# A change to a kernel

A Trainium2 kernel in raw Bass. Each change is traced through the code before it is run; then its result is given, and at the end why.

## The inputs

From the reference program:

~~~python
kernel_name = 'mk_metaformer_d2_conv_nchw256_r2_0f2673'
~~~

The reference program's inputs, by name, type and shape:

~~~text
x: float32 [2, 128, 48, 48]
L0_conv_qkv_w: float32 [384]
L0_conv_qkv_b: float32 [384]
L0_conv_out_w: float32 [128, 128]
L0_conv_pos_table: float32 [225, 8]
L0_ffn_router_w: float32 [8, 128]
L0_ffn_w1: float32 [8, 128, 128]
L0_ffn_b1: float32 [8, 128]
L0_ffn_w2: float32 [8, 128, 128]
L0_ffn_b2: float32 [8, 128]
L1_conv_W1: float32 [1, 1, 9, 1, 1]
L1_conv_W2: float32 [32, 1, 9, 9]
L1_conv_conv1_w: float32 [32, 128]
L1_conv_conv1_b: float32 [32]
L1_conv_conv2_w: float32 [128, 32]
L1_conv_conv2_b: float32 [128]
L1_conv_gn1_g: float32 [32]
L1_conv_gn1_b: float32 [32]
L1_conv_gnm_g: float32 [32]
L1_conv_gnm_b: float32 [32]
L1_conv_gn2_g: float32 [128]
L1_conv_gn2_b: float32 [128]
L1_ffn_gate_w: float32 [128, 16]
L1_ffn_gate_b: float32 [16]
L1_ffn_w1: float32 [16, 128, 256]
L1_ffn_w2: float32 [16, 128, 256]
L1_ffn_w3: float32 [16, 256, 128]
~~~

## The kernel

This version passes the check below. Parts that the changes do not touch are left out, as marked.

~~~python
import concourse.bass as bass
from concourse import mybir
from contextlib import ExitStack
def metaformer_program(nc, x_tok, params, consts, pos_bias, out_wT, conv1_wT, conv2_wT, w2_rows, w1_conv,
                       router_wT, gate_wT, gate_b, moe0_w1, moe0_w2, moe0_b1, moe0_b2, moe1_w12, moe1_w3, out):
    fp32 = mybir.dt.float32
    i32 = mybir.dt.int32
    ALU = mybir.AluOpType
    ACT = mybir.ActivationFunctionType
    AX = mybir.AxisListType.X
    ds = bass.ds
    P = 128
    NB = 2
    IMG = 48
    NT = IMG * IMG
    TT = NT // P
    HEADS, HD, WS, WK = 8, 16, 4, 8
# ... lines 18 to 22 left out
    GRID = NW + 1
    GROW = GRID * Q
    TG = 3
    NG = TT // TG
    EX = (8, 16)
    RING = 4
    GW = 1
    BITS = 4
    J = -(-((2 * NT + (P - 1) * EX[1]) // P) // RING) * RING
    WORDS = J // RING
# ... lines 33 to 39 stand in the diff
    HALF = NT // 4 // 2
    KX, KA = 9, 3
    names = {}
    ctx = ExitStack()
    with ctx:
        def sb(name, shape, dt=fp32):
            return ctx.enter_context(nc.sbuf_tensor(name, shape, dt))
        def S(name):
            if name not in names:
                names[name] = ctx.enter_context(nc.semaphore(name))
            return names[name]
        banks = [ctx.enter_context(nc.psum_tensor(f"bank{i}", [P, 512], fp32)) for i in range(8)]
        xs_dram = [nc.dram_tensor(f"sorted_x{b}", (J * P, P), fp32).ap() for b in range(NB)]
        ys_dram = [nc.dram_tensor(f"sorted_y{b}", (J * P, P), fp32).ap() for b in range(NB)]
        xv_dram = [nc.dram_tensor(f"windows{b}", (GRID * GROW, P), fp32).ap() for b in range(NB)]
        comb_dram = [nc.dram_tensor(f"combine{b}", (NG * ROWS, P), fp32).ap() for b in range(NB)]
        XT = [sb(f"residual{b}", [P, TT, P]) for b in range(NB)]
        TN = [sb(f"normed{b}", [P, TT, P]) for b in range(NB)]
        QY = [sb(f"qy{b}", [P, NT]) for b in range(NB)]
        big = sb("padded_or_w12", [P, EX[1] * 512 + 4 * RING * P])
        KG = [big[:, b * GRID * GROW:(b + 1) * GRID * GROW].rearrange("p (y n) -> p y n", n=GROW) for b in range(NB)]
        W = HW_ * KEYS
        o = NB * GRID * GROW
# ... lines 63 to 65 left out
        W12 = big[:, 0:EX[1] * 512].rearrange("p (e h) -> p e h", h=512)
        W3 = sb("w3", [P, EX[1], 2, P])
        n = EX[0] * P
        moe0 = sb("moe0_or_conv1", [P, 2 * n])
        W1E, W2E = (moe0[:, k * n:(k + 1) * n].rearrange("p (e c) -> p e c", c=P) for k in range(2))
        B1C = sb("moe0_b1", [P, EX[0]])
        B2D = sb("moe0_b2", [ROWS, DG])
        CM = [sb(f"chan_major{b}", [P, NT]) for b in range(NB)]
        o = 2 * HALF
        HC = [sb("conv_mid", [P, 2, HALF]), moe0[:, 0:o].rearrange("p (h n) -> p h n", n=HALF)]
# ... lines 76 to 82 stand in the diff
        PTB = gath[:, 8 * W:12 * W]
        PTS = [PTB[:, 2 * h * W:2 * (h + 1) * W].rearrange("p (n w m) -> p n w m", w=2, m=P) for h in range(2)]
        OS = [att2[:, (2 + h) * W:(3 + h) * W].rearrange("p (a h w q) -> p a h w q", a=2, h=2, q=Q) for h in range(2)]
        TOEP = sb("toeplitz", [P, KA * KX, P])
        CON = sb("consts", [P, 5 * P + HEADS // 2 + 2 + 32 + 7 * 32 + EMAX + J + TT + RING])
        IDN, TRI, ONE, G2, G8 = (CON[:, k * P:(k + 1) * P] for k in range(5))
# ... lines 89 to 106 left out
        RW = [sb("router_w", [P, EX[0]]), sb("gate_w", [P, EX[1]])]
        GB = sb("gate_b", [P, EX[1]])
        MXS = sb("score_max", [P, 2, HW_])
        RSM = sb("prob_sum", [P, 2, HW_])
        RRC = sb("prob_rsum", [P, 2, HW_])
        STT = [sb(f"ln_stats{b}", [P, TT, 6]) for b in range(NB)]
        LNV = sb("ln_values", [P, 6, TT])
        RT = sb("route", [P, 6, EMAX * TT])
        RS = sb("route_small", [P, 8, EMAX])
        RV = sb("route_rows", [P, 4, TT])
# ... lines 117 to 123 stand in the diff
        def carve(n, width):
            nonlocal o
            views = [att2[:, o + k * width:o + (k + 1) * width] for k in range(n)]
            o += n * width
            return views
        XTS, SG, HID = carve(2, P), carve(2, 256), carve(4, 256)
# ... lines 130 to 132 left out
        CMT = [a.rearrange("p (g n) -> p g n", n=P) for a in carve(NB, NG * P)]
        CMS = carve(1, 2 * P)[0]
        o = EX[1] * 512
        HB = [big[:, o + k * DG:o + (k + 1) * DG] for k in range(DRING)]
        XG, YG = ([big[:, o + (2 * k + h) * RING * P:o + (2 * k + h + 1) * RING * P].rearrange("p (r c) -> p r c", c=P)
                   for h in range(2)] for k in range(2))
        XS, YS = ([g[h][:, r, :] for h in range(2) for r in range(RING)] for g in (XG, YG))
        ZER = sb("zeros", [P, 512])
        GST = sb("gn_stats", [P, 6, 6])
        GVB = [sb(f"gn_values{b}", [P, 12]) for b in range(NB)]
        def of_step(a, wy, hf):
            return a[:, :].rearrange("p (r w h q) -> p r w h q", w=HW_, h=2, q=Q)[:, wy, :, hf, :]
        def attend(step, n):
            def at(k):
                b, s = divmod(n - k, STEPS)
                return (n - k, b, s // 2) if 0 <= b < NB else None
            step(n % 2, at)
        block = ctx.enter_context(nc.Block())
        def groups(kind, *where):
            return [(kind, *where, g) for g in range(NG)]
        def spread(first, last, pieces):
            marks = {}
            for n, *some in pieces:
                marks.setdefault(n, []).extend(some)
            assert all(first <= n < last for n in marks)
            for n in range(first, last):
                yield ("D", n)
                yield from marks.get(n, ())
        def every(start, step, pieces):
            return [(start + int(k * step), piece) for k, piece in enumerate(pieces)]
        def taps(b, first, last):
            return [("XT", b, m, min(m + 3, last)) for m in range(first, last, 3)]
# ... lines 165 to 183 stand in the diff
                  *routing(1, 0), *taps(1, 24, 36), ("RC", 1, 0), ("RE", 1, 0), *taps(1, 36, 54), ("RS", 0),
                  ("GN", "XM", 1), ("GS", "XM", 1), ("GQ", "XM", 1), ("XMH", 1), *[("XU", 1, n) for n in range(8)],
                  ("GN", "XU", 1), ("GS", "XU", 1), ("GQ", "XU", 1), *groups("XUH", 1), *groups("XZ", 1),
                  *routing(1, 1), ("RC", 1, 1), ("RE", 1, 1), ("RS", 1),
                  *[("M", b) for b in range(NB)], *[("F", b) for b in range(NB)]]
        group_no = {ph: k for k, ph in enumerate(ph for ph in order if ph[0] in ("LNA", "YA", "RT", "XG", "XZ"))}
        lns = [ph[1:] for ph in order if ph[0] == "LN"]
        gns = [ph[1:] for ph in order if ph[0] == "GN"]
        normed_by = {"LNA": ("LNA",), "XG": ("XL",), "RT": ("LR",)}
# ... lines 193 to 196 left out
        def t_wait_all_read(eng, *ph):
            last = [group_no[(*ph, g)] for g in range(NG)]
# ... lines 199 to 202 left out
        def normed_group(pe, *ph):
            kind, *where, b, g = ph
            pe.wait_ge(S("ln_done"), lns.index((*normed_by[kind], *where, b)) * NG + g + 1)
            pe_group(pe, group_no[ph], [TN[b][:, g * TG + k, :] for k in range(TG)])
# ... lines 207 to 215 left out
        HBANK, YBANK, LBANK, XBANK = (2, 3), (4, 5), (7, 2), 6
        def gn_cols(ph):
            name, b = ph
            return banks[{"XC": C1, "XM": TAP, "XU": UP}[name][b][0]][:, DG:DG + 2]
# ... lines 220 to 224 left out
        def gather_part(t):
            return t // TG if t < TT - 1 else NG
        def run(**phases):
            for name, *where in order:
                if name in phases:
                    phases[name](*where)
        def tile_groups(eng, b, step, lag, experts=True):
            E = EX[1]
# ... lines 233 to 236 left out
            def group(q, h, w, first=False, last=False):
# ... lines 238 to 241 left out
                for r in range(RING if not last else lag):
                    def expert(k):
                        slot = r - k
                        bits = word["now"] if slot >= 0 else word["before"]
                        shift = BITS * (slot % RING)
# ... lines 247 to 261 left out
        def _(sp):
            for b in range(NB):
                sp.dma_start(XT[b][:, :, :], x_tok[b]).then_inc(S(f"x_in{b}"), 16)
# ... lines 265 to 273 left out
            sp.dma_start(W2E[:, :, :], moe0_w2).then_inc(S("moe0_in"), 16)
            sp.dma_start(B1C[:, :], moe0_b1).then_inc(S("moe0_in"), 16)
            sp.dma_start(B2D[:, :], moe0_b2).then_inc(S("moe0_in"), 16)
# ... lines 277 to 279 left out
            def windows_out(b):
                sp.wait_ge(S("ln_done"), (lns.index(("LNA", b)) + 1) * NG)
                two = grid(b)[0:NW].rearrange("(g two) x n c -> two g x n c", two=2)
                tn = TN[b][:, :, :].rearrange("p (g k) c -> p k g c", k=TG)
                for k, half, x0, p0, p1 in ((0, 0, 0, 0, P), (1, 0, 8, 0, P // 2), (1, 1, 0, P // 2, P), (2, 1, 4, 0, P)):
                    dst = two[half][:, x0:x0 + (p1 - p0) // Q].rearrange("g x n c -> (x n) g c")
                    sp.dma_start(dst, tn[p0:p1, k]).then_inc(S(f"window_rows{b}"), 16)
            def window_edges(b):
# ... lines 288 to 293 left out
                rows = xv_dram[b].rearrange("(y x a f) c -> y a x (f c)", y=GRID, x=GRID, a=WS)
                for a in range(WS):
                    sp.dma_start(rows[NW][a], rows[NW - 1][WS - 1]).then_inc(S(f"window_bottom{b}"), 16)
            def values(n):
                b, s = divmod(n, STEPS)
                row, hf = divmod(s, 2)
# ... lines 300 to 311 left out
                v = xs_dram[b].rearrange("(n r p) c -> n p r c", p=P, r=RING)
                for n in range(J // RING):
                    sp.dma_start(v[n], ZER[:, :].rearrange("p (r c) -> p r c", c=P)).then_inc(S(f"sorted_zero{b}"), 16)
            def combine_rows(b):
                sp.wait_ge(S("comb_out"), b + 1)
                sp.dma_start(comb_dram[b][0:P, :], CMS[:, 0:P]).then_inc(S(f"comb_stored{b}"), 16)
# ... lines 318 to 329 stand in the diff
                def load(q, h, b=b):
                    xs = xs_dram[b].rearrange("(q r p) c -> q p r c", p=P, r=RING)
                    if not isinstance(q, int) or q >= 2:
                        sp.wait_ge(S("x_transposed"), RING * (q - 1) + b * J)
                    elif b:
                        sp.wait_ge(S("x_transposed"), b * J)
                    sp.dma_start(XG[h], xs[ds(q, 1)].rearrange("o p r c -> p (o r) c")).then_inc(S(f"xs_in{h}"), 16)
# ... lines 337 to 356 left out
            for b in range(NB):
                windows_out(b)
            for b in range(NB):
                window_edges(b)
            for n in range(NB * STEPS):
                values(n)
            sp.wait_ge(S("attn_y"), NB * NW)
            sp.wait_ge(S("scores"), NB * STEPS)
# ... lines 365 to 375 stand in the diff
            moe(0)
            moe(1)
            for b in range(NB):
                for g in range(NG):
                    sp.wait_ge(S("out_ready"), b * NG + g + 1)
                    sp.dma_start(out[b, :, g * TG:(g + 1) * TG, :], XT[b][:, g * TG:(g + 1) * TG, :]).then_inc(S("out_stored"), 16)
            sp.wait_ge(S("out_stored"), 16 * NB * NG)
        @block.gpsimd
        def _(pool):
# ... lines 385 to 389 left out
            for a in range(KA):
                for r in range(4):
                    nc.gpsimd.tensor_tensor(TOEP[:, a * KX:(a + 1) * KX, 32 * r:32 * r + 32], I32.unsqueeze(1).broadcast_to([P, KX, 32]),
                                            W2R[:, 4 * a - r + 3, :].unsqueeze(2).broadcast_to([P, KX, 32]), ALU.mult)
            nc.gpsimd.tensor_scalar(BAND[:, :], DJ[:, 0:32], W1C[:, 1:2], None, ALU.mult).then_inc(S("band"), 1)
            for j in range(1, 7):
                nc.gpsimd.tensor_scalar(BND[:, :], DJ[:, 32 * j:32 * j + 32], W1C[:, j + 1:j + 2], None, ALU.mult).then_inc(S("band"), 1)
                pool.wait_ge(S("band"), 2 * j)
                nc.gpsimd.tensor_tensor(BAND[:, :], BAND[:, :], BND[:, :], ALU.add).then_inc(S("band"), 1)
                pool.wait_ge(S("band"), 2 * j + 1)
            for r in range(4):
                blk = TOEP[32 * r:32 * r + 32, KX + KX // 2, 32 * r:32 * r + 32]
                nc.gpsimd.tensor_tensor(blk, blk, BAND[32 * r:32 * r + 32, :], ALU.add).then_inc(S("toeplitz"), 1)
                pool.wait_ge(S("toeplitz"), r + 1)
            def queries(n, b, row):
                if n % STEPS == 0:
                    pool.wait_ge(S("q_ready"), NG * (b + 1))
# ... lines 407 to 409 left out
                nc.gpsimd.tensor_tensor(out_, of_step(QY[b], row, n % 2).unsqueeze(2).broadcast_to([P, HW_, HEADS // 2, Q]),
                                        HM.unsqueeze(1).unsqueeze(3).broadcast_to([P, HW_, HEADS // 2, Q]),
                                        ALU.mult).then_inc(S("qbd"), 1)
            def shift(n):
# ... lines 414 to 416 left out
                nc.gpsimd.tensor_tensor(sb_, sb_, MXS[:, hf, :].unsqueeze(2).broadcast_to([P, HW_, KEYS]), ALU.subtract).then_inc(S("shifted"), 1)
            def norm(n):
# ... lines 419 to 424 left out
                nc.gpsimd.tensor_tensor(pn, pe_, RRC[:, hf, :].unsqueeze(2).broadcast_to([P, HW_, KEYS]), ALU.mult).then_inc(S("probs"), 1)
            def att(hf, at):
# ... lines 427 to 432 left out
                    shift(at(0)[0])
                if at(-2):
                    queries(*at(-2))
            def add_normed(*ph):
                *ln, g = ph
# ... lines 438 to 453 stand in the diff
                pool.wait_ge(S(f"sorted_zero{b}"), 16 * (J // RING))
                for t in range(TT):
                    for k in range(2):
                        nc.gpsimd.indirect_dma_start(xs_dram[b], bass.IndirectOffsetOnAxis(ap=POS[b][:, k, t:t + 1], axis=0),
                                                     TN[b][:, t, :], None).then_inc(S(f"scattered{b}"), 16)
            def gather(b):
# ... lines 460 to 466 stand in the diff
                    for k in range(2):
# ... lines 468 to 474 stand in the diff
                hf = n % 2
                if n == 0:
                    for k in range(NB):
                        t_wait_all_read(pe, "LNA", k)
                pe.wait_ge(S("edge"), b + 1)
# ... lines 480 to 517 left out
            def att(hf, at):
# ... lines 519 to 528 left out
            def attended(b, g):
                if g == 0:
                    pe.wait_ge(S("attn_y"), NB * NW)
                pe_group(pe, group_no[("YA", b, g)], [QY[b][:, (g * TG + k) * P:(g * TG + k + 1) * P] for k in range(TG)])
            def route_a(l, b, g):
                E = EX[l]
# ... lines 535 to 539 left out
                def logits(g):
                    t_wait_read(pe, group_no[("RT", l, b, g)])
                    for t in range(g * TG, (g + 1) * TG):
                        ins = nc.tensor.matmul(banks[LBANK[l]][:, t * E:(t + 1) * E], CM[b][:, t * P:(t + 1) * P], RW[l][:, :], start=True, stop=True)
                    return ins
                normed_group(pe, "RT", l, b, g)
                if g:
                    logits(g - 1)
                if g == NG - 1:
                    logits(g).then_inc(S("logits"), 1)
            def comb_rows(b):
# ... lines 551 to 557 stand in the diff
                def hid(n):
                    b, m = divmod(n, NG * EX[0])
                    g, e = divmod(m, EX[0])
                    if n == 0:
                        pe.wait_ge(S("moe0_in"), 64)
                    if e == 0:
                        t_wait_read(pe, group_no[("RT", 0, b, g)])
                    if n >= 2:
                        pe.wait_ge(S("gelu"), n - 1)
                    nc.tensor.matmul(banks[HBANK[n % 2]][:, 0:DG], W1E[:, e, :], CM[b][:, g * DG:(g + 1) * DG],
                                     start=True, stop=True).then_inc(S("h_full"), 1)
# ... lines 569 to 586 stand in the diff
                    ym(n - DLAG)
            def route_b(b):
                E = EX[1]
                pe.wait_ge(S("chosen"), b + 1)
                nc.tensor.matmul(banks[6][:, 0:TT * E], TRI, RT[:, 5, 0:TT * E], start=True, stop=True)
                nc.tensor.matmul(banks[7][:, 0:TT * E], ONE, RT[:, 5, 0:TT * E], start=True, stop=True).then_inc(S("prefix"), 1)
            def moe(b):
                if b == 0:
                    pe.wait_ge(S("moe1_in"), 32)
                    for k in range(NB):
                        t_wait_all_read(pe, "RT", 1, k)
# ... lines 598 to 639 left out
            def conv1(b):
                t_wait_all_read(pe, "XG", b)
                if b == 0:
                    pe.wait_ge(S("comb_out"), NB)
                else:
                    pe.wait_ge(S("gelu"), DN)
# ... lines 646 to 648 left out
                        ins = nc.tensor.matmul(banks[C1[b][hh]][32 * r:32 * r + 32, 0:HALF], C1W[:, :],
                                               xin[:, hh * NW * NW // 2:(hh + 1) * NW * NW // 2, r, :], start=True, stop=True)
                ins.then_inc(S("conv1"), 1)
            def taps(b, first, last):
                if first == 0:
                    pe.wait_ge(S("hp_ready"), b + 1)
# ... lines 655 to 661 stand in the diff
                    ins = nc.tensor.matmul(banks[TAP[b][hh]][:, 0:HALF], TOEP[:, n, :],
                                           HP[b][:, hh * NW // 2 + a:hh * NW // 2 + a + NW // 2, kx:kx + IMG],
                                           start=(n == 0), stop=(n == KA * KX - 1))
                if last == 2 * KA * KX:
                    ins.then_inc(S("conv2"), 1)
            def conv2(b, n):
                k = len(UP[b])
                r, hh = divmod(n, 2)
# ... lines 670 to 677 left out
            def conv_sum(b, g):
                pe.wait_ge(S("z3_ready"), b * NG + g + 1)
                pe_group(pe, group_no[("XZ", b, g)], [QY[b][:, (g * TG + k) * P:(g * TG + k + 1) * P] for k in range(TG)])
            run(LNA=lambda *w: normed_group(pe, "LNA", *w), A=lambda n: attend(att, n), YA=attended, RT=route_a, RX=comb_rows, D=dense, RS=route_b, M=moe,
                XG=lambda *w: normed_group(pe, "XG", *w), XC=conv1, XT=taps, GS=group_stats, XU=conv2, XZ=conv_sum)
        @block.scalar
        def _(act):
# ... lines 685 to 687 left out
            def evac(dst, *ph):
                n, g = group_no[ph], ph[-1]
                t_wait_full(act, n)
                t_read(nc.scalar.activation(dst[:, g * TG * P:(g + 1) * TG * P], banks[n % 2][:, 0:TG * P], ACT.Copy), n)
            def lna(b, g):
# ... lines 693 to 696 left out
                src = banks[n % 2][:, 0:TG * P]
                nc.scalar.activation(QY[b][:, g * TG * P:(g + 1) * TG * P], src, ACT.Identity, bias=QS[:, 1:2], scale=QS[:, 0:1]).then_inc(S("q_ready"), 1)
# ... lines 699 to 727 left out
            def att(hf, at):
# ... lines 729 to 734 left out
                if hf == 0 and at(8):
                    y_out(*at(8)[1:])
            def logit_exp(l, b):
                act.wait_ge(S("logit_shift"), l * NB + b + 1)
                nc.scalar.activation(RT[:, 1, 0:TT * EX[l]], RT[:, 0, 0:TT * EX[l]], ACT.Exp).then_inc(S("logit_exp"), 1)
            def dense(n):
# ... lines 741 to 747 stand in the diff
                def xt(j, r):
                    act.wait_ge(S("x_transposed"), j + 1 + b * J)
                    if not isinstance(j, int) or b or j >= RING:
                        act.wait_ge(S("h_full1"), j + 1 - RING + b * J)
                    nc.scalar.activation(XTS[r][:, :], banks[r % 2][:, 0:P], ACT.Copy).then_inc(S("xt_out"), 1)
                def nonlin(j, r):
# ... lines 754 to 761 left out
                def step(j, r, h, expert, load):
                    ok = lambda k: not isinstance(j, int) or 0 <= j - k < J
                    if ok(0):
                        xt(j, r)
# ... lines 766 to 771 left out
                gv, n = GVB[b], gns.index((name, b))
                act.wait_ge(S("gn_var"), n + 1)
                nc.scalar.activation(gv[:, 6:7], gv[:, 5:6], ACT.Sqrt).then_inc(S("gn_std"), 1)
            def gn_coef(name, b):
                act.wait_ge(S("gn_coef"), gns.index((name, b)) + 1)
                return {"bias": GVB[b][:, 8:9], "scale": GVB[b][:, 7:8]}
# ... lines 778 to 784 stand in the diff
                norm = gn_coef("XC", b)
                act.wait_ge(S("pad_zero"), b + 1)
                for hh in range(2):
                    ins = nc.scalar.activation(HP[b][:, 1 + hh * NW // 2:1 + (hh + 1) * NW // 2, 4:4 + IMG],
                                               HC[b][:, hh, :].rearrange("p (a x) -> p a x", x=IMG), ACT.Identity, **norm)
                ins.then_inc(S("hp_ready"), 1)
            def conv_mid(b):
                norm = gn_coef("XM", b)
# ... lines 793 to 795 left out
            def conv2(b, n):
                cm = CM[b][:, :].rearrange("p (n y x) -> p n y x", y=WS, x=WS)
                r, hh = divmod(n, 2)
# ... lines 799 to 802 left out
            def conv_out(b, g):
                norm = gn_coef("XU", b)
                cols = slice(g * DG, (g + 1) * DG)
                nc.scalar.activation(QY[b][:, cols], CM[b][:, cols], ACT.Relu, **norm).then_inc(S("z3_ready"), 1)
            def route_a(l, b, g):
                if l == 1:
                    act.wait_ge(S("z3_ready"), (b + 1) * NG)
                evac(CM[b], "RT", l, b, g)
            act.wait_ge(S("consts_in"), 64)
            run(SQ=sqrt_of, LNA=lna, A=lambda n: attend(att, n), RT=route_a, RE=logit_exp, D=dense, M=moe,
                XG=lambda b, g: evac(QY[b], "XG", b, g), XCE=conv1, GQ=gn_sqrt, XCH=conv_padded, XMH=conv_mid, XU=conv2, XUH=conv_out)
        @block.vector
        def _(dve):
# ... lines 816 to 820 left out
            tt, ts = nc.vector.tensor_tensor, nc.vector.tensor_scalar
            def tile_stats(b, g):
                for t in range(g * TG, (g + 1) * TG):
                    ins = nc.vector.bn_stats(STT[b][:, t, :], XT[b][:, t, :])
                if g == NG - 1:
                    link(ins)
            def layer_norm(*ph):
                b, eps = ph[-1], 1e-5 if ph[0] == "LR" else 1e-6
# ... lines 829 to 831 left out
                tt(LNV[:, 0, :], me, mo, ALU.add)
                tt(LNV[:, 1, :], me, mo, ALU.subtract)
                link(tt(LNV[:, 2, :], ve, vo, ALU.add))
                ts(LNV[:, 0, :], LNV[:, 0, :], 0.5, None, ALU.mult)
                link(tt(LNV[:, 1, :], LNV[:, 1, :], LNV[:, 1, :], ALU.mult))
                link(nc.vector.scalar_tensor_tensor(LNV[:, 3, :], LNV[:, 1, :], float(P // 4), LNV[:, 2, :], ALU.mult, ALU.add))
                ts(LNV[:, 3, :], LNV[:, 3, :], 1.0 / P, eps, ALU.mult, ALU.add).then_inc(S("ln_var"), 1)
                dve.wait_ge(S("ln_std"), lns.index(ph) + 1)
                if ph == ("LR", 0, b):
                    dve.wait_ge(S(f"window_rows{b}"), 64)
                link(nc.vector.reciprocal(LNV[:, 5, :], LNV[:, 4, :]))
                for t in range(TT):
                    ins = ts(TN[b][:, t, :], XT[b][:, t, :], LNV[:, 0, t:t + 1], LNV[:, 5, t:t + 1], ALU.subtract, ALU.mult)
                    if t % TG == TG - 1:
                        ins.then_inc(S("ln_done"), 1)
            def first_stats(b):
                dve.wait_ge(S(f"x_in{b}"), 16)
                if b == 0:
                    dve.wait_ge(S("consts_in"), 64)
                    ts(QS[:, 0:1], QW, HD ** -0.5, None, ALU.mult)
                    ts(QS[:, 1:2], QB, HD ** -0.5, None, ALU.mult).then_inc(S("q_scaled"), 1)
                    for a in range(2):
                        ins = ts(OWP[:, a, :], OWT[:, :], PAR[:, a:a + 1], None, ALU.mult)
                    link(ins)
                for g in range(NG):
                    tile_stats(b, g)
            def edges():
                for k in range(NB):
                    t_wait_all_read(dve, "LNA", k)
                    right = KG[k].rearrange("p y (x a e) -> p x y a e", a=WS, e=WS)
                    link(nc.vector.tensor_copy(right[:, NW, 0:NW], right[:, NW - 1, 0:NW, :, WS - 1:WS].broadcast_to([P, NW, WS, WS])))
                    rows = KG[k].rearrange("p y (x a e) -> p y a x e", a=WS, e=WS)
                    nc.vector.tensor_copy(rows[:, NW], rows[:, NW - 1, WS - 1:WS].broadcast_to([P, WS, GRID, WS])).then_inc(S("edge"), 1)
            def three(ap):
                return ap.rearrange("p (w k) -> p w k", k=KEYS)
            def top(n):
# ... lines 868 to 871 left out
                tt(three(SB_[hf]), three(banks[2 + hf][:, 0:W]), BIAS[:, :].unsqueeze(1).broadcast_to([P, HW_, KEYS]), ALU.add).then_inc(S("biased"), 1)
                dve.wait_ge(S("biased"), n + 1)
                nc.vector.tensor_reduce(MXS[:, hf, :], three(SB_[hf]), AX, ALU.max).then_inc(S("maxed"), 1)
            def sums(n):
                hf = n % 2
                dve.wait_ge(S("exps"), n + 1)
                nc.vector.tensor_reduce(RSM[:, hf, :], three(PE_[hf]), AX, ALU.add).then_inc(S("summed"), 1)
# ... lines 879 to 882 left out
            def att(hf, at):
# ... lines 884 to 887 left out
            def add_group(m, b, g):
                t_wait_full(dve, m)
                xt = XT[b][:, g * TG:(g + 1) * TG, :]
                t_read(tt(xt, xt, banks[m % 2][:, 0:TG * P].rearrange("p (t c) -> p t c", c=P), ALU.add), m)
                t_wait_read(dve, m)
                tile_stats(b, g)
            def attended(b, g):
                add_group(group_no[("YA", b, g)], b, g)
            def route_views(l):
                E = EX[l]
                return (lambda k: RT[:, k, 0:TT * E].rearrange("p (t e) -> p t e", e=E), [RV[:, k, :] for k in range(4)],
                        lambda v: v.unsqueeze(2).broadcast_to([P, TT, E]), lambda v: v.unsqueeze(1).broadcast_to([P, TT, E]))
            def choose(l, b):
                E, n = EX[l], l * NB + b
# ... lines 902 to 905 left out
                if l:
                    link(tt(row(0), lg, over_t(GB[:, :]), ALU.add))
                    lg = row(0)
                link(nc.vector.tensor_reduce(v[0], lg, AX, ALU.max))
                tt(row(0), lg, over_e(v[0]), ALU.subtract).then_inc(S("logit_shift"), 1)
                dve.wait_ge(S("logit_exp"), n + 1)
                link(nc.vector.tensor_reduce(v[0], row(1), AX, ALU.add))
                link(nc.vector.reciprocal(v[1], v[0]))
                link(tt(row(1), row(1), over_e(v[1]), ALU.mult))
                for k in range(2):
                    link(nc.vector.tensor_reduce(v[k], row(1), AX, ALU.max))
                    link(tt(row(0), row(1), over_e(v[k]), ALU.is_equal))
                    link(tt(row(0), row(0), over_t(REV[:, 0:E]), ALU.mult))
                    link(nc.vector.tensor_reduce(v[2], row(0), AX, ALU.max))
                    link(tt(row(2 + k), row(0), over_e(v[2]), ALU.is_equal))
                    if k == 0:
                        link(nc.vector.scalar_tensor_tensor(row(1), row(2), -2.0, row(1), ALU.mult, ALU.add))
                if l:
                    tt(row(5), row(2), row(3), ALU.add).then_inc(S("chosen"), 1)
                link(tt(v[2], v[0], v[1], ALU.add))
                if l == 0:
                    link(nc.vector.tensor_scalar_max(v[2], v[2], 1e-12))
                link(nc.vector.reciprocal(v[3], v[2]))
                tt(GATE[b][:, 0, :], v[0], v[3], ALU.mult)
                ins = tt(GATE[b][:, 1, :], v[1], v[3], ALU.mult)
                if l == 0:
                    link(ins)
# ... lines 933 to 939 stand in the diff
                    dve.wait_ge(S("comb_stored0"), 32)
                n = NG * ROWS - P
# ... lines 942 to 962 stand in the diff
                row, v, over_e, over_t = route_views(l)
                dve.wait_ge(S("prefix"), b + 1)
                tot = RT[:, 0, 0:c].rearrange("p (e t) -> p e t", t=TT)
                one = RT[:, 1, 0:c].rearrange("p (e t) -> p e t", t=TT)
                nc.vector.memset(RT[:, 1, 0:c], 1.0).then_inc(S("dve_chain"), 1)
# ... lines 968 to 970 left out
                link(nc.vector.tensor_tensor_scan(RT[:, 4, 0:c], RT[:, 1, 0:c], RT[:, 0, 0:c], 0.0, ALU.mult, ALU.add))
                run_ = RT[:, 4, 0:c].rearrange("p (e t) -> p e t", t=TT)
                cnt, nt, st, en = (RS[:, k, 0:E] for k in range(4))
                nc.vector.tensor_copy(cnt, run_[:, :, TT - 1])
                link(tt(tot, run_, tot, ALU.subtract))
                tmp = RT[:, 1, 0:c].rearrange("p (e t) -> p e t", t=TT)
                link(tt(tmp, cnt.unsqueeze(2).broadcast_to([P, E, TT]), T128.unsqueeze(1).broadcast_to([P, E, TT]), ALU.is_gt))
                link(nc.vector.tensor_reduce(nt, tmp, AX, ALU.add))
                link(nc.vector.tensor_tensor_scan(en, ONE[:, 0:E], nt, 0.0, ALU.mult, ALU.add))
                link(tt(st, en, nt, ALU.subtract))
                link(nc.vector.scalar_tensor_tensor(RT[:, 4, 0:c].rearrange("p (t e) -> p e t", e=E), st.unsqueeze(2).broadcast_to([P, E, TT]),
                                                    float(P), tot, ALU.mult, ALU.add))
                link(tt(row(4), row(4), banks[6][:, 0:c].rearrange("p (t e) -> p t e", e=E), ALU.add))
                for k in range(2):
                    link(tt(row(0), row(2 + k), row(4), ALU.mult))
                    link(nc.vector.tensor_reduce(v[2], row(0), AX, ALU.add))
# ... lines 987 to 992 left out
                for hh in range(2):
                    link(tt(ej, en.unsqueeze(1).broadcast_to([P, jh, E]), JI[:, hh * jh:(hh + 1) * jh].unsqueeze(2).broadcast_to([P, jh, E]), ALU.is_le))
                    link(nc.vector.tensor_reduce(RT[:, 1, hh * jh:(hh + 1) * jh], ej, AX, ALU.add))
                link(nc.vector.tensor_scalar_min(RT[:, 1, 0:J], RT[:, 1, 0:J], float(E - 1)))
                er = RT[:, 1, 0:J].rearrange("p (g r) -> p g r", r=RING)
                link(tt(er, er, POW.unsqueeze(1).broadcast_to([P, WORDS, RING]), ALU.mult))
                link(nc.vector.tensor_reduce(RV4[:, 0:WORDS], er, AX, ALU.add))
                nc.vector.tensor_copy(EPK[b][:, :], RV4[:, 0:WORDS]).then_inc(S(f"experts{b}"), 1)
            def moe(b):
# ... lines 1002 to 1006 left out
                def first(j, r):
# ... lines 1008 to 1010 left out
                    tt(HID[r][:, :], SG[r % 2][:, :], banks[2 + r % 2][:, 256:512], ALU.mult).then_inc(S("hid1"), 1)
# ... lines 1012 to 1023 left out
            def combine(b):
                for g in range(NG):
                    for part in range(g, g + (2 if g == NG - 1 else 1)):
                        tiles = [t for t in range(g * TG, (g + 1) * TG) if gather_part(t) == part]
                        dve.wait_ge(S(f"gathered{part}"), 16 * 2 * len(tiles) * (b + 1))
                        for k in range(2):
                            for t in tiles:
                                ins = nc.vector.scalar_tensor_tensor(XT[b][:, t, :], G[k][:, t, :], GATE[b][:, k, t:t + 1], XT[b][:, t, :], ALU.mult, ALU.add)
# ... lines 1032 to 1034 left out
            def gn(ph, chunks, gamma, beta):
# ... lines 1036 to 1040 left out
                ts(gv[:, 0:1], gv[:, 2:3], 1.0, None, ALU.mult)
                link(tt(gv[:, 4:5], gv[:, 2:3], gv[:, 2:3], ALU.mult))
                tt(gv[:, 1:2], gv[:, 4:5], gv[:, 3:4], ALU.add).then_inc(S("gn_in"), 1)
# ... lines 1044 to 1046 left out
                link(tt(gv[:, 4:5], gv[:, 2:3], gv[:, 2:3], ALU.mult))
                link(tt(gv[:, 5:6], gv[:, 3:4], gv[:, 4:5], ALU.subtract))
                ts(gv[:, 5:6], gv[:, 5:6], 1e-5, None, ALU.add).then_inc(S("gn_var"), 1)
                dve.wait_ge(S("gn_std"), n + 1)
                link(nc.vector.reciprocal(gv[:, 9:10], gv[:, 6:7]))
                link(tt(gv[:, 7:8], gv[:, 9:10], gamma, ALU.mult))
                link(tt(gv[:, 10:11], gv[:, 2:3], gv[:, 7:8], ALU.mult))
                tt(gv[:, 8:9], beta, gv[:, 10:11], ALU.subtract).then_inc(S("gn_coef"), 1)
            def conv1(b):
                dve.wait_ge(S("hc_ready"), 2 * (b + 1))
                gn(("XC", b), [HC[b][:, hh, :] for hh in range(2)], N1G, N1B)
            def conv_mid(b):
                dve.wait_ge(S("conv2"), b + 1)
                dve.wait_ge(S("hp_ready"), b + 1)
                gn(("XM", b), [banks[TAP[b][hh]][:, 0:HALF] for hh in range(2)], NMG, NMB)
# ... lines 1062 to 1065 left out
            def conv_sum(b, g):
                if g == 0:
                    dve.wait_ge(S(f"normed_added{b}"), 2 * NG)
                add_group(group_no[("XZ", b, g)], b, g)
            def group_norm(name, b):
                {"XC": conv1, "XM": conv_mid, "XU": conv2}[name](b)
            run(LN=layer_norm, EDGE=edges, A=lambda n: attend(att, n), YA=attended, RC=choose, RX=comb_rows, D=dense, RS=slots, M=moe,
                GN=group_norm, XZ=conv_sum, F=combine)
def constants():
    import numpy as np
    P, E, J, TT = 128, 16, 52, 18
# ... lines 1077 to 1079 left out
    cols = [np.eye(P), p[:, None] < p[None, :], np.ones((P, P)),
# ... lines 1081 to 1083 left out
            np.broadcast_to(E - np.arange(E), (P, E)), np.broadcast_to(np.arange(J), (P, J)),
            np.broadcast_to(128 * np.arange(TT), (P, TT)), np.broadcast_to(16 ** np.arange(4), (P, 4))]
    return np.ascontiguousarray(np.concatenate([np.asarray(c, np.float32) for c in cols], axis=1))
def kernel(**inputs):
# ... lines 1088 to 1092 left out
    P = 128
# ... lines 1094 to 1111 left out
    bc = lambda v: np.broadcast_to(v, (P,) + v.shape)
# ... lines 1113 to 1132 left out
~~~

## The check

Each version is built for the chip and then run in the instruction-level simulator with its race detector on. The run must end, and the outputs must be finite and agree with the reference within bounds. A version can fail by a data race, a semaphore race, a deadlock, NaN or inf, wrong values, a read of memory that it has not written, or a refusal by the build. The simulator fills memory that was never written with NaN and refuses most reads of bytes that still belong to an earlier tile.

## Change 1, to the kernel above

~~~diff
--- before.py
+++ after.py
@@ -33,7 +33,7 @@
     EMAX = max(EX)
     DG = TG * P
     DN = NB * NG * EX[0]
-    DLAG, DRING = 4, 5
+    DLAG, DRING = 3, 4
     ROWS = EX[0] * TG
     C4 = 32
     CB, CX = NW + 2, IMG + 8
@@ -76,7 +76,6 @@
         HP = [sb("conv_padded", [P, CB, CX]), moe0[:, o:o + CB * CX].rearrange("p (a x) -> p a x", x=CX)]
         gath = sb("gathered_or_att", [P, 2 * TT * P])
         G = [gath[:, k * TT * P:(k + 1) * TT * P].rearrange("p (t c) -> p t c", c=P) for k in range(2)]
-        GB_ = [gath[:, k * 4 * DG:(k + 1) * 4 * DG].rearrange("p (e n) -> p e n", n=DG) for k in range(3)]
         SB_, PE_ = ([gath[:, (2 * k + h) * W:(2 * k + h + 1) * W] for h in range(2)] for k in range(2))
         PN_ = [gath[:, (4 + k) * W:(5 + k) * W] for k in range(4)]
         att2 = sb("att2_or_moe", [P, 14 * P])
@@ -117,7 +116,7 @@
         RV4 = sb("route_packed", [P, J // RING])
         EJ = sb("expert_cmp", [P, EMAX * J // 2])
         EPK = [sb(f"experts_of_tiles{b}", [P, WORDS], i32) for b in range(NB)]
-        COMB = sb("combine", [P, NG, EX[0], TG])
+        COMB = [sb(f"gates{b}", [P, NG, EX[0], TG]) for b in range(NB)]
         POS = [sb(f"slot{b}", [P, 2, TT], i32) for b in range(NB)]
         GATE = [sb(f"gate{b}", [P, 2, TT]) for b in range(NB)]
         o = 0
@@ -165,19 +164,22 @@
         def routing(l, b):
             return [("LN", "LR", l, b), ("SQ", "LR", l, b), *groups("RT", l, b)]
         half = DN // 2
+        SLOTS = NB * NG * (EX[0] + 1)
+        def y_slot(n):
+            return n + n // EX[0]
         order = [("LN", "LNA", 0), ("SQ", "LNA", 0), *groups("LNA", 0), ("LN", "LNA", 1), ("SQ", "LNA", 1), *groups("LNA", 1), ("EDGE",),
                  *[("A", n) for n in range(NB * STEPS + 8)],
                  *groups("YA", 0), *routing(0, 0), *groups("AN", "LR", 0, 0)]
-        order += spread(0, 4, [])
-        order += [("RC", 0, 0), ("RE", 0, 0), ("RX", 0), *groups("YA", 1), ("LN", "LR", 0, 1)]
-        order += spread(4, half + DLAG, [
-            (7, ("SQ", "LR", 0, 1)), *every(10, 1, groups("RT", 0, 1)), *every(12, 4, groups("AN", "LR", 0, 1)),
+        order += spread(0, 3, [])
+        order += [("RC", 0, 0), ("RE", 0, 0), ("RX", 0), *groups("YA", 1), ("LN", "LR", 0, 1), ("SQ", "LR", 0, 1)]
+        order += spread(3, half + DLAG, [
+            *every(10, 1, groups("RT", 0, 1)), *every(12, 4, groups("AN", "LR", 0, 1)),
             (17, ("RC", 0, 1)), (19, ("RE", 0, 1)), (33, ("RX", 1))])
-        order += [("LN", "XL", 0)]
+        order += [("LN", "XL", 0), ("SQ", "XL", 0)]
         order += spread(half + DLAG, DN + DLAG, [
-            (55, ("SQ", "XL", 0)), *every(58, 1, groups("XG", 0)), *every(60, 3, groups("AN", "XL", 0)),
-            (65, ("XC", 0)), (66, ("XCE", 0), ("GN", "XC", 0)), (69, ("GS", "XC", 0)), (71, ("GQ", "XC", 0)), (73, ("XCH", 0)),
-            *every(75, 1, taps(0, 0, 54)), (93, ("GN", "XM", 0)), (95, ("GS", "XM", 0)), (97, ("GQ", "XM", 0)), (98, ("XMH", 0))])
+            *every(58, 1, groups("XG", 0)), *every(60, 3, groups("AN", "XL", 0)),
+            (65, ("XC", 0)), (66, ("XCE", 0), ("GN", "XC", 0)), (67, ("GS", "XC", 0)), (67, ("GQ", "XC", 0)), (73, ("XCH", 0)),
+            *every(75, 1, taps(0, 0, 54)), (93, ("GN", "XM", 0)), (94, ("GS", "XM", 0)), (94, ("GQ", "XM", 0)), (98, ("XMH", 0))])
         order += [("LN", "XL", 1), ("SQ", "XL", 1), *[("XU", 0, n) for n in range(8)], ("GN", "XU", 0), ("GS", "XU", 0), ("GQ", "XU", 0),
                   *groups("XUH", 0), *groups("XG", 1), ("XC", 1), ("XCE", 1), ("GN", "XC", 1), ("GS", "XC", 1), ("GQ", "XC", 1), ("XCH", 1),
                   *taps(1, 0, 9), *groups("XZ", 0), *groups("AN", "XL", 1), *taps(1, 9, 24),
@@ -318,12 +320,6 @@
                 sp.dma_start(comb_dram[b][P:NG * ROWS, :], CMS[0:NG * ROWS - P, P:2 * P]).then_inc(S(f"comb_stored{b}"), 16)
                 sp.wait_ge(S(f"comb_stored{b}"), 32)
                 sp.dma_start(CMT[b][0:ROWS, :, :], comb_dram[b].rearrange("(g r) p -> r g p", r=ROWS)).then_inc(S(f"comb_rows{b}"), 16)
-            def gates(k):
-                b, q = divmod(k, 2 * NG)
-                if k >= 3:
-                    sp.wait_ge(S("gated"), 4 * (k - 2))
-                rows = comb_dram[b][q * 4 * TG:(q + 1) * 4 * TG, :].rearrange("r p -> (r p)")
-                sp.dma_start(GB_[k % 3].rearrange("p e n -> p (e n)"), rows.unsqueeze(0).broadcast_to([P, 4 * DG])).then_inc(S(f"gates{k % 3}"), 16)
             def moe(b):
                 n = J // RING
                 ys = ys_dram[b].rearrange("(q r p) c -> q p r c", p=P, r=RING)
@@ -365,11 +361,7 @@
             sp.wait_ge(S("weighed"), NB * STEPS)
             sp.dma_start(W12, moe1_w12).then_inc(S("moe1_in"), 16)
             combine_rows(0)
-            for k in range(10):
-                gates(k)
             combine_rows(1)
-            for k in range(10, 4 * NG):
-                gates(k)
             sp.wait_ge(S("zeros_set"), 1)
             for b in range(NB):
                 zero_fill(b)
@@ -438,16 +430,9 @@
                 b, tiles = ln[-1], slice(g * TG, (g + 1) * TG)
                 pool.wait_ge(S("ln_done"), lns.index(tuple(ln)) * NG + g + 1)
                 nc.gpsimd.tensor_tensor(XT[b][:, tiles, :], XT[b][:, tiles, :], TN[b][:, tiles, :], ALU.add).then_inc(S(f"normed_added{b}"), 1)
-            def dense(n):
-                if n < DN:
-                    k = n // 4
-                    pool.wait_ge(S("gelu"), n + 1)
-                    if n % 4 == 0:
-                        pool.wait_ge(S(f"gates{k % 3}"), 16 * (k // 3 + 1))
-                    nc.gpsimd.tensor_tensor(HB[n % DRING], HB[n % DRING], GB_[k % 3][:, n % 4, :], ALU.mult).then_inc(S("gated"), 1)
             def pad(b):
                 if b == 1:
-                    pool.wait_ge(S("y_used"), DN)
+                    pool.wait_ge(S("y_used"), SLOTS)
                     nc.gpsimd.memset(HP[1][:, :, :], 0.0).then_inc(S("pad_zero"), 1)
             def scatter(b):
                 pool.wait_ge(S(f"routed{b}"), 1)
@@ -460,7 +445,7 @@
                 for h in range(2):
                     pool.wait_ge(S(f"ys_out{h}"), 16 * (b + 1) * through_buffer(h))
                 if b == 0:
-                    pool.wait_ge(S("gated"), DN)
+                    pool.wait_ge(S("y_read"), SLOTS)
                 for t in range(TT):
                     if b and t % TG == 0:
                         pool.wait_ge(S("out_ready"), t // TG + 1)
@@ -468,7 +453,7 @@
                         nc.gpsimd.indirect_dma_start(G[k][:, t, :], None, ys_dram[b],
                                                      bass.IndirectOffsetOnAxis(ap=POS[b][:, k, t:t + 1], axis=0)
                                                      ).then_inc(S(f"gathered{gather_part(t)}"), 16)
-            run(A=lambda n: attend(att, n), AN=add_normed, D=dense, XC=pad, RS=scatter, F=gather)
+            run(A=lambda n: attend(att, n), AN=add_normed, XC=pad, RS=scatter, F=gather)
         @block.tensor
         def _(pe):
             def scores(n, b, row):
@@ -551,7 +536,7 @@
                 pe.wait_ge(S("comb_set"), b + 1)
                 if b:
                     pe.wait_ge(S("comb_out"), b)
-                c = COMB[:, :, :, :].rearrange("p g e t -> p (g e t)")
+                c = COMB[b][:, :, :, :].rearrange("p g e t -> p (g e t)")
                 nc.tensor.transpose(banks[XBANK][:, 0:P], c[:, 0:P], IDN)
                 nc.tensor.transpose(banks[XBANK][0:NG * ROWS - P, P:2 * P], c[:, P:NG * ROWS], IDN).then_inc(S("comb_t"), 1)
             def dense(n):
@@ -569,18 +554,20 @@
                 def ym(n):
                     gg, e = divmod(n, EX[0])
                     b, g = divmod(gg, NG)
-                    acc = banks[YBANK[gg % 2]]
-                    pe.wait_ge(S("gated"), n + 1)
-                    if e == 0:
+                    slot = y_slot(n)
+                    acc = banks[YBANK[slot % 2]]
+                    pe.wait_ge(S("gelu"), n + 1)
+                    if slot >= 2:
+                        pe.wait_ge(S("y_read"), slot - 1)
+                    for t in range(TG):
+                        ins = nc.tensor.matmul(acc[:, t * P:(t + 1) * P], HB[n % DRING][:, t * P:(t + 1) * P], W2E[:, e, :], start=True, stop=True)
+                    ins.then_inc(S("y_used"), 1)
+                    if e == EX[0] - 1:
                         if g == 0:
                             pe.wait_ge(S(f"comb_rows{b}"), 16)
-                        if gg >= 2:
-                            pe.wait_ge(S("y_read"), gg - 1)
-                        nc.tensor.matmul(acc[:, 0:DG], CMT[b][0:ROWS, g, :], B2D[:, :], start=True, stop=False)
-                    for t in range(TG):
-                        ins = nc.tensor.matmul(acc[:, t * P:(t + 1) * P], HB[n % DRING][:, t * P:(t + 1) * P], W2E[:, e, :],
-                                               start=False, stop=(e == EX[0] - 1 and t == TG - 1))
-                    ins.then_inc(S("y_used"), 1)
+                        pe.wait_ge(S("y_read"), slot)
+                        nc.tensor.matmul(banks[YBANK[(slot + 1) % 2]][:, 0:DG], CMT[b][0:ROWS, g, :], B2D[:, :],
+                                         start=True, stop=True).then_inc(S("y_used"), 1)
                 if n < DN:
                     hid(n)
                 if n >= DLAG:
@@ -655,7 +642,7 @@
                     if b == 0:
                         pe.wait_ge(S("toeplitz"), 4)
                     else:
-                        pe.wait_ge(S("y_read"), NB * NG)
+                        pe.wait_ge(S("y_read"), SLOTS)
                 for m in range(first, last):
                     hh, n = divmod(m, KA * KX)
                     a, kx = divmod(n, KX)
@@ -741,7 +728,7 @@
                 if n < DN:
                     act.wait_ge(S("h_full"), n + 1)
                     if n >= DRING:
-                        act.wait_ge(S("y_used"), n - DRING + 1)
+                        act.wait_ge(S("y_used"), y_slot(n - DRING) + 1)
                     e = n % EX[0]
                     nc.scalar.activation(HB[n % DRING], banks[HBANK[n % 2]][:, 0:DG], ACT.Gelu, bias=B1C[:, e:e + 1]).then_inc(S("gelu"), 1)
             def moe(b):
@@ -778,7 +765,7 @@
             def conv1(b):
                 act.wait_ge(S("conv1"), b + 1)
                 if b == 1:
-                    act.wait_ge(S("y_used"), DN)
+                    act.wait_ge(S("y_used"), SLOTS)
                 for hh in range(2):
                     nc.scalar.activation(HC[b][:, hh, :], banks[C1[b][hh]][:, 0:HALF], ACT.Identity, bias=C1B).then_inc(S("hc_ready"), 1)
             def conv_padded(b):
@@ -933,7 +920,7 @@
                     tt(row(0), row(2), over_e(GATE[b][:, 0, :]), ALU.mult)
                     link(tt(row(1), row(3), over_e(GATE[b][:, 1, :]), ALU.mult))
                     parts = [RT[:, k, 0:c].rearrange("p (g t e) -> p g t e", e=E, t=TG) for k in range(2)]
-                    tt(COMB[:, :, :, :].rearrange("p g e t -> p g t e"), parts[0], parts[1], ALU.add).then_inc(S("comb_set"), 1)
+                    tt(COMB[b][:, :, :, :].rearrange("p g e t -> p g t e"), parts[0], parts[1], ALU.add).then_inc(S("comb_set"), 1)
             def comb_rows(b):
                 dve.wait_ge(S("comb_t"), b + 1)
                 if b:
@@ -942,21 +929,32 @@
                 nc.vector.tensor_copy(CMS[:, 0:P], banks[XBANK][:, 0:P])
                 nc.vector.tensor_copy(CMS[0:n, P:2 * P], banks[XBANK][0:n, P:2 * P]).then_inc(S("comb_out"), 1)
             def dense(n):
-                if n >= DLAG and (n - DLAG) % EX[0] == EX[0] - 1:
-                    added((n - DLAG) // EX[0])
-            def added(gg):
+                if n < DLAG:
+                    return
+                gg, e = divmod(n - DLAG, EX[0])
                 b, g = divmod(gg, NG)
-                if g == 0:
+                slot = y_slot(n - DLAG)
+                if g == 0 and e == 0:
                     dve.wait_ge(S(f"normed_added{b}"), NG)
-                dve.wait_ge(S("y_used"), EX[0] * (gg + 1))
+                    dve.wait_ge(S("comb_set"), b + 1)
+                if slot:
+                    dve.wait_ge(S("y_read"), slot)
+                dve.wait_ge(S("y_used"), slot + 1)
+                acc = banks[YBANK[slot % 2]]
+                for t in range(TG):
+                    xt = XT[b][:, g * TG + t, :]
+                    ins = nc.vector.scalar_tensor_tensor(xt, acc[:, t * P:(t + 1) * P], COMB[b][:, g, e, t:t + 1], xt, ALU.mult, ALU.add)
+                ins.then_inc(S("y_read"), 1)
+                if e == EX[0] - 1:
+                    added(gg, slot + 1)
+            def added(gg, slot):
+                b, g = divmod(gg, NG)
+                dve.wait_ge(S("y_read"), slot)
+                dve.wait_ge(S("y_used"), slot + 1)
                 xt = XT[b][:, g * TG:(g + 1) * TG, :]
-                tt(xt, xt, banks[YBANK[gg % 2]][:, 0:DG].rearrange("p (t c) -> p t c", c=P), ALU.add).then_inc(S("y_read"), 1)
-                if g:
-                    dve.wait_ge(S("y_read"), gg)
-                    tile_stats(b, g - 1)
-                if g == NG - 1:
-                    dve.wait_ge(S("y_read"), gg + 1)
-                    tile_stats(b, g)
+                tt(xt, xt, banks[YBANK[slot % 2]][:, 0:DG].rearrange("p (t c) -> p t c", c=P), ALU.add).then_inc(S("y_read"), 1)
+                dve.wait_ge(S("y_read"), slot + 1)
+                tile_stats(b, g)
             def slots(b):
                 l, E = 1, EX[1]
                 c = TT * E
~~~

### Trace

**Step 1. Hunks in order.**
- DLAG goes 4 to 3, DRING 5 to 4; the HB ring in `big` shrinks.
- GB_ (views of `gath`) is removed.
- COMB becomes two tensors, `gates0` and `gates1`.
- SLOTS and y_slot are added; SQ, GS and GQ move in the order; the first spread ends before 3 and the second starts at 3.
- SP loses the gates DMAs. Pool loses dense; pad(1) waits `y_used`, gather(0) waits `y_read`, both for SLOTS.
- PE: comb_rows reads COMB[b]; ym uses banks 4 and 5 per expert, with the bias in its own slot; taps(1) waits `y_read` SLOTS.
- ACT: the HB reuse wait and conv1(1) wait change.
- DVE: COMB[b] is written; dense applies the gate into XT; added takes the bias.

**Step 2. Counts.** NG = 18/3 = 6, DN = 96, SLOTS = 2·6·9 = 108. y_slot(0)=0 and y_slot(7)=7, with bias 8; y_slot(8)=9; y_slot(95)=95+11=106, with bias 107. Every slot gets one `y_used` and one `y_read`, so both end at 108. The SLOTS waits are reachable and mean all of them. The spreads are 0..2, 3..50 and 51..98. Marks 33 and 98 lie inside, and 18 tap pieces run 75..92, so the assert holds.

**Step 3. Can PE overwrite a Y bank still being read?** An expert slot s waits `y_read >= s-1`, which is the read of s-2 in the same bank. Slot 2 waits 1. The bias after slot 7 is slot 8 in bank 4 and waits 7, the read of slot 6. Slot 9 waits 8. The last bias, 107, waits 106. DVE waits `y_used >= slot + 1` before each read, so the other direction holds too. PE writes one bank while DVE reads the other.

**Step 4. Slots 0 and 1 have no `y_read` wait; bank 5 is now used at n=1.** Are earlier readers of banks 4 and 5 finished? ym(0) is in D3, after RX 0, where PE waits `comb_set >= 1`. DVE raises that in RC, after all its attention work. ym also waits `gelu >= 1`, which ACT raises after its attention work. Both possible readers are covered.

**Step 5. HB ring.** ACT at n=4 waits y_slot(0)+1 = 1, ym(0), issued in PE's D3. At n=12 it waits y_slot(8)+1 = 10, exactly ym(8). At n=95 it waits y_slot(91)+1 = 103. PE waits `gelu` n+1 before reading. With Pool gone nobody else touches HB. The later XG loads overlap HB; DVE reaches routing only after waiting `y_used` 108, which covers PE's last read. The line tying the first SP load to scatter is left out.

**Step 6. Does a blocked DVE close a cycle through the two Y banks?** GN XC 0 blocks DVE after D66 until GS and GQ, now after D67. DVE's D66 takes m=63, slot 70, and bias 71, so `y_read` is 72. PE's D67 runs ym(64), slot 72, needing 71, with e=0 and no bias: it passes and GS follows. ACT's D67 needs y_slot(63)+1 = 71, issued in PE's D66. No cycle.

GN XM 0 blocks after D93: m=90, slot 101, `y_read` 102. PE's D94 has slot 102 needing 101, e=3. ACT's D94 needs 102, available after PE's D93. It also passes.

**Step 7. RC 0 1 at 17 with RE at 19.** This gap was not narrowed. DVE has done m=14, slot 15, so `y_read` is 16. PE's D18: ym(15), slot 16, needs 15; its bias needs `y_read >= 16`, met exactly. PE's D19 issues hid(19) first, waiting `gelu >= 18`, which ACT has from D17; then ym(16), slot 18, needs 17 and stalls. ACT's D19 needs h_full 20, already coming from hid(19), and y_used y_slot(15)+1 = 17, given in D18. ACT reaches RE, raises `logit_exp`, and DVE goes on. The stall ends.

**Step 8. LN with SQ.** Each moved SQ directly follows its LN. ACT waits for `ln_var`, DVE waits for `ln_std`, and neither needs a later D phase. For XL 0, PE's D50 and its bias need only slots DVE finished earlier.

**Step 9. XT hazards.** At slot 0 DVE waits `normed_added0 >= 6` and `comb_set >= 1`. For batch 1 (D51) it waits 6 and 2; AN of batch 1 no longer sits behind Pool's dense and depends on `ln_done`. Each expert waits `y_read >= slot`, so the previous in-place update has completed: at slot 9 the count is 9, bias included. The Trainium skill's VectorE page warns that its DRAIN does not make a same-engine read after write safe; this wait closes it. In added(0, 8), the wait for 8 is met by slot 7's increment, and then 9 precedes bn_stats. Pool's later AN XL waits `ln_done`, after the DVE reads.

**Step 10. Operands.** scalar_tensor_tensor has one PSUM tensor, XT in SBUF, and a [P,1] COMB column in SBUF. The PSUM page limits VectorE to one PSUM tensor input, which is kept. Three start=True matmuls share one bank in disjoint 128-column ranges; `first_mm` clears bits, not data, and nothing accumulates onto these results. The bias has K=24 on both operands and 384 columns, within 512.

**Step 11. Values.** HB as lhsT makes output rows tokens, so COMB[b][:, g, e, t] is the gate of that token in tile 3g+t. Gating after W2 equals gating before it by linearity. The bias term still takes transposed gates. COMB[1], written in RC 0 1, no longer touches COMB[0], still in use until D50.

**Step 12. Removed gate loads.** SP's combine_rows(0) issues its DMAs before waiting for comb_out 2, given at mark 33, so `comb_rows0` arrives for the first bias. CMS reuse keeps `comb_stored0 >= 32`. gather(0) writes gath after `y_read` 108, past every attention access. The `gates` and `gated` semaphores have no printed waiter left.

**Step 13. Batch-1 reuse and space.** HC[1] and HP[1] overlay W1E and W2E; `y_used` 108 follows PE's last reads. TAP[1] waits `y_read` 108. The waits inside conv2 (670 to 677) are left out and cannot be judged. SBUF grows by 6·8·3·4 = 576 bytes; the total cannot be formed. The names `gates0` and `gates1` differ from `gate0` and `gate1`.

**Step 14. Weighing.** No printed line yields a fault. The riskiest new access is the per-expert in-place update of XT from two alternating banks, closed by `dve.wait_ge(S("y_read"), slot)` and `pe.wait_ge(S("y_read"), slot - 1)`. The tightest deadlock case, the bias at D18, meets its count exactly. The remaining risk lies in left-out waits on the rescaled semaphores. The forecast is a pass.

Verdict before the run: it passes the check (chance of passing: 88 in 100).

### Result

The version passed the check. It also gave the right result on a Trainium2 chip.

## Why change 1 passed

A near version deadlocked:

~~~text
DeadlockException: Deadlock detected!
simulate(): machine quiescent with 22 timeline(s) still parked — deadlock:
  core 0 I-3325: parked on SemWait { wait: SyncWait { sync_type: semaphore, id: 173, ant_name: Some("comb_set"), wait_mode: sem_ge_imm, wait_value: Some(1), wait_reg: None }, receive_overhead_ns: 29 }
  core 0 I-345: parked on SemWait { wait: SyncWait { sync_type: semaphore, id: 120, ant_name: Some("comb_out"), wait_mode: sem_ge_imm, wait_value: Some(1), wait_reg: None }, receive_overhead_ns: 0 }
[cut]
~~~

From that version to this one:

~~~diff
--- before.py
+++ after.py
@@ -171,14 +171,14 @@
                  *[("A", n) for n in range(NB * STEPS + 8)],
                  *groups("YA", 0), *routing(0, 0), *groups("AN", "LR", 0, 0)]
-        order += spread(0, 4, [])
-        order += [("RC", 0, 0), ("RE", 0, 0), ("RX", 0), *groups("YA", 1), ("LN", "LR", 0, 1)]
-        order += spread(4, half + DLAG, [
-            (7, ("SQ", "LR", 0, 1)), *every(10, 1, groups("RT", 0, 1)), *every(12, 4, groups("AN", "LR", 0, 1)),
+        order += spread(0, 3, [])
+        order += [("RC", 0, 0), ("RE", 0, 0), ("RX", 0), *groups("YA", 1), ("LN", "LR", 0, 1), ("SQ", "LR", 0, 1)]
+        order += spread(3, half + DLAG, [
+            *every(10, 1, groups("RT", 0, 1)), *every(12, 4, groups("AN", "LR", 0, 1)),
             (17, ("RC", 0, 1)), (19, ("RE", 0, 1)), (33, ("RX", 1))])
-        order += [("LN", "XL", 0)]
+        order += [("LN", "XL", 0), ("SQ", "XL", 0)]
         order += spread(half + DLAG, DN + DLAG, [
-            (55, ("SQ", "XL", 0)), *every(58, 1, groups("XG", 0)), *every(60, 3, groups("AN", "XL", 0)),
-            (65, ("XC", 0)), (66, ("XCE", 0), ("GN", "XC", 0)), (69, ("GS", "XC", 0)), (71, ("GQ", "XC", 0)), (73, ("XCH", 0)),
-            *every(75, 1, taps(0, 0, 54)), (93, ("GN", "XM", 0)), (95, ("GS", "XM", 0)), (97, ("GQ", "XM", 0)), (98, ("XMH", 0))])
+            *every(58, 1, groups("XG", 0)), *every(60, 3, groups("AN", "XL", 0)),
+            (65, ("XC", 0)), (66, ("XCE", 0), ("GN", "XC", 0)), (67, ("GS", "XC", 0)), (67, ("GQ", "XC", 0)), (73, ("XCH", 0)),
+            *every(75, 1, taps(0, 0, 54)), (93, ("GN", "XM", 0)), (94, ("GS", "XM", 0)), (94, ("GQ", "XM", 0)), (98, ("XMH", 0))])
         order += [("LN", "XL", 1), ("SQ", "XL", 1), *[("XU", 0, n) for n in range(8)], ("GN", "XU", 0), ("GS", "XU", 0), ("GQ", "XU", 0),
                   *groups("XUH", 0), *groups("XG", 1), ("XC", 1), ("XCE", 1), ("GN", "XC", 1), ("GS", "XC", 1), ("GQ", "XC", 1), ("XCH", 1),
~~~

The easiest break is a phase placed where DVE waits for something that a later phase in the same `order` gives. With `DLAG` 3, DVE's `dense(3)` is its first consuming trip and waits `comb_set` for 1. Only DVE's own `choose`, phase `("RC", 0, 0)`, raises it. Here `spread(0, 3, [])` ends at D2, so RC comes before D3.

The near version kept `spread(0, 4, [])`, so D3 preceded RC and DVE waited for its own later increment. The message shows `comb_set` at 1 unmet (both DVE in D3 and PE in RX 0 wait for it; the line shown is likely PE's) and `comb_out` at 1 unmet (likely SP in `combine_rows(0)`, starved behind DVE). In the passing kernel before the change, DVE's `dense` had no `comb_set` wait and `DLAG` was 4.

Some of the other moved marks matter too, by count, though that run stopped first (not run). With `("GQ", "XC", 0)` at 71, DVE would stop at `y_read` 72 while PE's D69 needs 73. With `("GS", "XM", 0)` at 95 and `("GQ", "XM", 0)` at 97, the printed counts show no deadlock: DVE would stop at 102, PE's D95 needs 102, and ACT's `dense` does nothing from D96 on, so only PE's D96 would stall until DVE goes on. The rule is from the code: Pool, PE, ACT and DVE each issue in `order`, and a wait must be fed by something not behind it.

The trace in hindsight. The forecast was right. Steps 6 and 7 decided it: their counts for D67, D94 and D18 recount correctly. Step 4 places D3 after RX 0 for PE, and step 9 lists DVE's `comb_set` wait, but no step asks whether DVE's own RC precedes its D3, the point where the near version hung. Step 8 settles the moved SQ phases without counts. The result settles the open doubts for this version: the left-out conv2 waits of step 13 and the SP lines of step 5 caused no failure, and the unformed space total fits.

To carry over. When a pipeline lag shrinks or a wait moves into an earlier consumer phase, recheck on each engine that the phase raising that semaphore comes before the first waiting trip, and recount how far the others can run while that engine is blocked.
